# A change to a kernel

A Trainium2 kernel in Tile for eight cores. Each change is traced through the code before it is run; then its result is given, and at the end why.

## The inputs

From the reference program:

~~~python
kernel_name = 'mk_adj_ffn_d1_adj_r2_b35186'
~~~

The reference program's inputs, by name, type and shape, before any split over the cores:

~~~text
x: bfloat16 [10000, 128]
adj: bfloat16 [10000, 10000]
L0_gnn_item_feat: bfloat16 [10000, 128]
L0_gnn_W_item: bfloat16 [128, 128]
L0_gnn_b_item: bfloat16 [128]
L0_gnn_W_user: bfloat16 [128, 128]
L0_gnn_b_user: bfloat16 [128]
L0_ffn_Wg: bfloat16 [128, 8]
L0_ffn_bg: bfloat16 [8]
L0_ffn_bias: bfloat16 [8]
L0_ffn_W1: bfloat16 [8, 128, 256]
L0_ffn_b1: bfloat16 [8, 256]
L0_ffn_W2: bfloat16 [8, 256, 128]
L0_ffn_b2: bfloat16 [8, 128]
~~~

## The kernel

This version passes the check below.

~~~python
from contextlib import ExitStack
import concourse.tile as tile
from concourse import bass, mybir
from concourse.expressions import smax
from concourse.libnrt import CoreAddress, get_dma_mask_from_physical, logical_to_physical_core_id
BF = mybir.dt.bfloat16
F32 = mybir.dt.float32
U32 = mybir.dt.uint32
ACTF = mybir.ActivationFunctionType
ALU = mybir.AluOpType
POOL = mybir.EngineType.Pool
R = 1264
PRE = 112
QW = 2496
Q3 = 8720
N = 10000
EPS = 1e-5
GROUPS = [[0, 1], [2, 3], [4, 5], [6, 7], [8], [9]]
UNITS = [(0, 10), (10, 10), (20, 10), (30, 10)]
def input_shard_spec():
    return {}
def kernel(tc, ins, outs):
    import numpy as np
    nc = tc.nc
    adj, x, F = ins["adj"], ins["x"], ins["L0_gnn_item_feat"]
    out = outs[0]
    pid = nc.sync.partition_id()
    rowN = nc.sync.snap(pid * R, min_val=0, max_val=7 * R)
    rowP = nc.sync.snap(smax(pid * R - PRE, 0), min_val=0, max_val=7 * R - PRE)
    pid_a = nc.scalar.partition_id()
    rowA = nc.scalar.snap(pid_a * R, min_val=0, max_val=7 * R)
    rowPA = nc.scalar.snap(smax(pid_a * R - PRE, 0), min_val=0, max_val=7 * R - PRE)
    with ExitStack() as es:
        cpool = es.enter_context(tc.sbuf_pool(name="const", bufs=1))
        apool = es.enter_context(tc.sbuf_pool(name="adjp", bufs=6))
        tpool = es.enter_context(tc.sbuf_pool(name="tp", bufs=6))
        wpool = es.enter_context(tc.sbuf_pool(name="work", bufs=3))
        ps_g = es.enter_context(tc.psum_pool(name="psg", bufs=2))
        ps_h = es.enter_context(tc.psum_pool(name="psh", bufs=2))
        ps_y = es.enter_context(tc.psum_pool(name="psy", bufs=2))
        ps_m = es.enter_context(tc.psum_pool(name="psm", bufs=2))
        es.enter_context(tc.manual_schedule())
        def C(shape, dt, name):
            return cpool.tile(shape, dt, name=name)
        id_d = nc.inline_tensor(np.eye(128, dtype=mybir.dt.np(BF)), name="ident_d")
        io_d = nc.inline_tensor(np.tile(np.arange(8, dtype=np.float32), (128, 1)), name="iota_d")
        ident = C([128, 128], BF, "ident")
        iota = C([128, 8], F32, "iota")
        xt = C([128, 10, 128], BF, "xt")
        w2 = C([128, 2, 128], BF, "w2")
        ft = C([128, 40, 260], BF, "ft")
        bi = C([128, 128], BF, "bi")
        bu = C([1, 128], BF, "bu")
        ones = C([1, 128], BF, "ones")
        zer = C([128, 130], BF, "zer")
        brow = C([8, 256], BF, "brow")
        b2 = C([8, 128], BF, "b2")
        wg = C([128, 8], BF, "wg")
        gb2 = C([128, 2, 8], BF, "gb2")
        gb = C([128, 8], F32, "gb")
        W1 = C([128, 8, 256], BF, "W1")
        W2 = C([128, 8, 256], BF, "W2")
        at9 = [C([128, 4, 1280], BF, f"at9{c}") for c in range(2)]
        mhalf = C([128, 10], F32, "mhalf")
        nc.gpsimd.memset(mhalf[:], -0.5)
        nc.vector.memset(ft[:, :, 0:2], 1.0)
        nc.vector.memset(ft[:, :, 258:260], 1.0)
        nc.vector.memset(ones[:], 1.0)
        nc.vector.memset(zer[:], 0.0)
        recv = [C([128, 7, len(g) * 128], BF, f"recv{i}") for i, g in enumerate(GROUPS)]
        def urows(t):
            if t < 8:
                return (rowN + (t // 2) * 256 + t % 2, 2, 128)
            return (rowN + 1024, 1, 128) if t == 8 else (rowP, 1, 128)
        nc.scalar.dma_start(out=ident[:], in_=id_d[:, :])
        nc.scalar.dma_start(out=w2[:, 0, :], in_=ins["L0_gnn_W_item"][:, :])
        nc.scalar.dma_start(out=w2[:, 1, :], in_=ins["L0_gnn_W_user"][:, :])
        def load_f(q):
            b0, nb = UNITS[q]
            for a in range(4):
                n = 9 if (q == 3 and a < 3) else nb
                c0 = a * QW + b0 * 64 if (a < 3 or b0 < 20) else Q3 + (b0 - 20) * 64
                nc.sync.dma_start(out=ft[32 * a:32 * a + 32, b0:b0 + n, 2:258],
                                    in_=F[c0:c0 + n * 64, :].rearrange("(b i t) d -> i b (t d)", i=32, t=2))
            if b0 == 20:
                nc.gpsimd.memset(ft[96:120, 20, :], 0.0)
        chunks = {}
        def load_part(t, c, o, w):
            if (t, c) not in chunks:
                chunks[t, c] = apool.tile([128, 4, 1280], BF, name="at") if t < 9 else at9[c]
            at = chunks[t, c]
            r0, step, cnt = urows(t)
            for a in range(4):
                n = min(w, (1216 if (c == 1 and a < 3) else 1280) - o)
                c0 = o + (a * QW + c * 1280 if (a < 3 or c == 0) else Q3)
                src = adj[bass.ds(r0, 128, step=step) if step > 1 else bass.ds(r0, 128), c0:c0 + n]
                nc.sync.dma_start(out=at[32 * a:32 * a + 32, :, o:o + n], in_=src.rearrange("(n u) j -> u n j", u=32))
        def load_chunk(t, c):
            if t in (0, 9):
                for o in (0, 640):
                    load_part(t, c, o, 640)
            else:
                load_part(t, c, 0, 1280)
        load_part(0, 0, 0, 640)
        load_f(0)
        load_part(0, 0, 640, 640)
        for k in range(4):
            nc.scalar.dma_start(out=xt[:, 2 * k:2 * k + 2, :], in_=x[bass.ds(rowA + 256 * k, 256), :].rearrange("(p j) d -> p j d", j=2))
        nc.scalar.dma_start(out=xt[:, 8, :], in_=x[bass.ds(rowA + 1024, 128), :])
        nc.scalar.dma_start(out=xt[:, 9, :], in_=x[bass.ds(rowPA, 128), :])
        load_f(1)
        load_part(0, 1, 0, 640)
        load_f(2)
        load_part(0, 1, 640, 640)
        load_f(3)
        load_chunk(1, 0)
        load_chunk(1, 1)
        nc.gpsimd.dma_start(out=bi[:], in_=ins["L0_gnn_b_item"][None, :].broadcast_to([128, 128]))
        nc.gpsimd.dma_start(out=bu[:], in_=ins["L0_gnn_b_user"][None, :])
        nc.gpsimd.dma_start(out=wg[:], in_=ins["L0_ffn_Wg"][:, :])
        nc.gpsimd.dma_start(out=gb2[:, 0, :], in_=ins["L0_ffn_bg"][None, :].broadcast_to([128, 8]))
        nc.gpsimd.dma_start(out=gb2[:, 1, :], in_=ins["L0_ffn_bias"][None, :].broadcast_to([128, 8]))
        nc.gpsimd.dma_start(out=iota[:], in_=io_d[:, :])
        nc.gpsimd.dma_start(out=brow[:], in_=ins["L0_ffn_b1"][:, :])
        nc.gpsimd.dma_start(out=b2[:], in_=ins["L0_ffn_b2"][:, :])
        WT = C([128, 2, 128], BF, "WT")
        p = ps_m.tile([128, 2, 128], BF, name="m_ps")
        for i in range(2):
            nc.tensor.transpose(p[:, i, :], w2[:, i, :], ident[:])
        nc.scalar.copy(out=WT[:], in_=p[:])
        b1T = C([128, 2, 8], F32, "b1T")
        xnT = C([128, 10, 128], BF, "xnT")
        def norm_stats(src, js, tag):
            nt = len(js)
            st = wpool.tile([128, nt, 6], F32, name=f"st{tag}")
            mv = wpool.tile([128, nt, 2], F32, name=f"mv{tag}")
            for i, j in enumerate(js):
                nc.vector.bn_stats(out=st[:, i, :], in_=src(j))
            for i in range(nt):
                nc.vector.bn_aggr(out=mv[:, i, :], in_=st[:, i, :])
            rs = wpool.tile([128, nt, 2], F32, name=f"rs{tag}")
            nc.gpsimd.tensor_scalar(out=mv[:, :, 1:2], in0=mv[:, :, 1:2], scalar1=EPS, scalar2=None, op0=ALU.add)
            nc.gpsimd.tensor_tensor(out=rs[:, :, 0:1], in0=mv[:, :, 1:2], in1=mhalf[:, 0:nt].unsqueeze(2), op=ALU.pow)
            nc.gpsimd.tensor_scalar(out=mv[:, :, 0:1], in0=mv[:, :, 0:1], scalar1=-1.0, scalar2=None, op0=ALU.mult)
            nc.gpsimd.tensor_tensor(out=rs[:, :, 1:2], in0=mv[:, :, 0:1], in1=rs[:, :, 0:1], op=ALU.mult)
            return rs
        def normalise(src, js, rs, tag):
            xn = wpool.tile([128, len(js), 128], BF, name=f"xn{tag}")
            for i, j in enumerate(js):
                nc.scalar.activation(out=xn[:, i, :], in_=src(j), func=ACTF.Identity, bias=rs[:, i, 1:2], scale=rs[:, i, 0:1])
            return xn
        def transpose_tiles(xn, n, dst):
            p = ps_m.tile([128, n, 128], BF, name="m_ps")
            for q in range(n):
                nc.tensor.transpose(p[:, q, :], xn[:, q, :], ident[:])
            nc.scalar.copy(out=dst, in_=p[:])
        def ln1_stages():
            st = []
            for js in ([0, 1, 2, 3], [4, 5, 6, 7], [8, 9]):
                d = {}
                def a(js=js, d=d):
                    d["rs"] = norm_stats(lambda j: xt[:, j, :], js, "a")
                    d["xn"] = normalise(lambda j: xt[:, j, :], js, d["rs"], "a")
                def b(js=js, d=d):
                    transpose_tiles(d["xn"], len(js), xnT[:, js[0]:js[-1] + 1, :])
                st += [a, b]
            def c():
                p = ps_m.tile([128, 2, 8], BF, name="m_ps")
                for k in range(2):
                    nc.tensor.transpose(p[:, k, :], brow[:, k:256:2], ident[0:8, 0:8])
                nc.scalar.copy(out=b1T[:], in_=p[:])
                nc.vector.tensor_add(out=gb[:], in0=gb2[:, 0, :], in1=gb2[:, 1, :])
            return st + [c]
        cc = es.enter_context(tc.collective(replica_groups=[list(range(8))], shared_outs=[r[:] for r in recv], sems=len(GROUPS)))
        Ts = {}
        def transposes(t, q):
            at = chunks[t, q // 2]
            T = tpool.tile([128, 10, 4, 64], BF, name="T")
            s = (q % 2) * 640
            nb = 9 if q == 3 else 10
            nc.vector.transpose(T[:, 0:nb].rearrange("p b n u -> p n b u").bitcast(U32),
                                at[:, :, s:s + nb * 64].rearrange("p n (b u) -> p n b u", u=64).bitcast(U32))
            if q == 3:
                nc.vector.transpose(T[96:128, 9].bitcast(U32), at[96:128, :, 1216:1280].bitcast(U32))
            Ts[t, q] = T
        Gs = {}
        def matmuls(t, q, half):
            T = Ts[t, q]
            if q == 0 and half == 0:
                Gs[t] = ps_g.tile([128, 130], F32, name="G")
                nc.tensor.matmul(Gs[t][:], lhsT=zer[:, 0:128], rhs=zer[:], start=True, stop=False)
            G = Gs[t]
            for b in range(5 * half, 5 * half + 5):
                p0 = 96 if (q == 3 and b == 9) else 0
                v = T[p0:128, b].rearrange("p n (u t) -> p (n u) t", t=2)
                last = q == 3 and b == 9
                nc.tensor.matmul(G[:, 0:129], lhsT=v[:, :, 0], rhs=ft[p0:128, 10 * q + b, 1:130], start=False, stop=False)
                nc.tensor.matmul(G[:, 1:130], lhsT=v[:, :, 1], rhs=ft[p0:128, 10 * q + b, 130:259], start=False, stop=last)
        gsum = {}
        def drain(t):
            gt = wpool.tile([128, 128], BF, name=f"gt{t % 2}")
            nc.scalar.copy(out=gt[:], in_=Gs[t][:, 1:129])
            s = wpool.tile([128, 1], F32, name=f"s{t % 2}")
            j2 = wpool.tile([128, 2], F32, name=f"sj{t % 2}")
            nc.scalar.activation(out=j2[:], in_=Gs[t][:, 0:130:129], func=ACTF.Copy, accum_out=s[:])
            gsum[t] = (gt, s)
        sent = {}
        def store(g, home, tgt):
            total = sum(bin(get_dma_mask_from_physical(logical_to_physical_core_id(home[0] + q, home[1]), tgt)).count("1") for q in range(1, 8))
            cc.wait_inc(cc.sems[g], total, acquire=[recv[g][:]])
            if g < 4:
                store_rows(R + 256 * g, 7, 256, recv[g][:])
            elif g == 4:
                store_rows(R + 1024, 7, 128, recv[g][:])
            else:
                store_rows(R - PRE, 7, 128, recv[g][0:PRE])
        def store_rows(r0, n, w, src):
            base = out[r0:N, :]
            dst = bass.AP(base.tensor, base.offset, [[w, src.shape[0]], [R * 128, n], [1, w]])
            nc.gpsimd.dma_start(out=dst, in_=src)
        def exchange(g, o):
            sent[g] = o
            for arm in tc.SwitchCoreId([POOL], n=128):
                r = arm.logical % 8
                home = arm.logical - r
                tgt = logical_to_physical_core_id(home, arm.node_id_4)
                if r:
                    peer = CoreAddress.from_physical(tgt)
                    mask = get_dma_mask_from_physical(arm.pa.phys, tgt)
                    cc.remote_dma(recv[g][:, r - 1, :], o[:].rearrange("p j d -> p (j d)"), remote_sem=cc.sems[g],
                                  pid=peer.pnc, routing_id=peer.rid, dma_engine_mask=mask)
                else:
                    if g == 0:
                        cc.wait_entry_barrier(synchronizes=[recv[0][:]])
                    if g < 4:
                        nc.gpsimd.dma_start(out=out[256 * g:256 * g + 256, :].rearrange("(p j) d -> p j d", j=2), in_=o[:])
                    elif g == 4:
                        nc.gpsimd.dma_start(out=out[1024:1152, :], in_=o[:, 0, :])
                    for q in ([g - 1] if 0 < g < 5 else [4, 5] if g == 5 else []):
                        store(q, (home, arm.node_id_4), tgt)
        def post_stages(g, final):
            js = GROUPS[g]
            nt = len(js)
            U = nt * 128
            d = {}
            W = wpool.tile
            def p1():
                p = ps_m.tile([128, nt, 128], BF, name="m_ps")
                for i, t in enumerate(js):
                    nc.tensor.transpose(p[:, i, :], gsum[t][0][:], ident[:])
                d["gT"] = W([128, nt, 128], BF, name="gT")
                nc.scalar.copy(out=d["gT"][:], in_=p[:])
            def p2():
                p = ps_m.tile([128, nt, 128], F32, name="m_ps")
                z = W([128, nt, 128], F32, name="z")
                d["x1"] = W([128, nt, 128], F32, name="x1")
                for i, t in enumerate(js):
                    nc.tensor.matmul(p[:, i, :], lhsT=xnT[:, t, :], rhs=WT[:, 1, :], start=True, stop=False)
                    nc.tensor.matmul(p[:, i, :], lhsT=ones[:], rhs=bu[:], start=False, stop=False)
                    nc.tensor.matmul(p[:, i, :], lhsT=d["gT"][:, i, :], rhs=WT[:, 0, :], start=False, stop=True)
                for i, t in enumerate(js):
                    nc.vector.scalar_tensor_tensor(out=z[:, i, :], in0=bi[:], scalar=gsum[t][1][:, 0:1], in1=p[:, i, :], op0=ALU.mult, op1=ALU.add)
                nc.vector.scalar_tensor_tensor(out=d["x1"][:], in0=z[:], scalar=0.0, in1=xt[:, js[0]:js[-1] + 1, :], op0=ALU.max, op1=ALU.add)
            def p3():
                src = lambda i: d["x1"][:, i, :]
                rs = norm_stats(src, list(range(nt)), "b")
                d["xn2"] = normalise(src, list(range(nt)), rs, "b")
            def p4():
                d["xT2"] = W([128, nt, 128], BF, name="xT2")
                transpose_tiles(d["xn2"], nt, d["xT2"][:])
            def p5():
                p = ps_m.tile([128, nt, 8], F32, name="m_ps")
                for i in range(nt):
                    nc.tensor.matmul(p[:, i, :], lhsT=d["xT2"][:, i, :], rhs=wg[:], start=True, stop=True)
                L = W([128, nt, 8], F32, name="L")
                nc.vector.tensor_tensor(out=L[:], in0=p[:], in1=gb[:].unsqueeze(1).broadcast_to([128, nt, 8]), op=ALU.add)
                M8 = d["M8"] = W([128, nt, 8], F32, name="M8")
                I8 = d["I8"] = W([128, nt, 8], U32, name="I8")
                for i in range(nt):
                    nc.vector.max(out=M8[:, i, :], in_=L[:, i, :])
                    nc.vector.max_index(out=I8[:, i, :], in_max=M8[:, i, :], in_values=L[:, i, :])
            def p6():
                M8, I8 = d["M8"], d["I8"]
                ev = nc.vector if final else nc.gpsimd
                ws = W([128, nt, 4], F32, name="ws")
                ev.tensor_sub(out=ws[:, :, 0:1], in0=M8[:, :, 1:2], in1=M8[:, :, 0:1])
                nc.scalar.activation(out=ws[:, :, 3:4], in_=ws[:, :, 0:1], func=ACTF.Sigmoid)
                nc.scalar.activation(out=ws[:, :, 2:3], in_=ws[:, :, 0:1], func=ACTF.Sigmoid, scale=-1.0)
                IF = W([128, nt, 2], F32, name="IF")
                nc.vector.tensor_copy(out=IF[:], in_=I8[:, :, 0:2])
                cb = W([128, 2, nt, 8], F32, name="cb")
                nc.vector.tensor_tensor(out=cb[:], in0=iota[:].unsqueeze(1).unsqueeze(1).broadcast_to([128, 2, nt, 8]),
                                        in1=IF[:].rearrange("p n q -> p q n").unsqueeze(3).broadcast_to([128, 2, nt, 8]), op=ALU.is_equal)
                ev.tensor_tensor(out=cb[:], in0=cb[:], in1=ws[:, :, 2:4].rearrange("p n q -> p q n").unsqueeze(3).broadcast_to([128, 2, nt, 8]), op=ALU.mult)
                c = d["c"] = W([128, nt, 8], F32, name="c")
                ev.tensor_add(out=c[:], in0=cb[:, 0], in1=cb[:, 1])
                d["cbf"] = W([128, nt, 8], BF, name="cbf")
                ev.tensor_copy(out=d["cbf"][:], in_=c[:])
            def p7():
                p = ps_m.tile([8, nt, 128], BF, name="m_ps")
                for i in range(nt):
                    nc.tensor.transpose(p[:, i, :], d["cbf"][:, i, :], ident[:])
                d["cT"] = W([8, nt, 128], BF, name="cT")
                nc.scalar.copy(out=d["cT"][:], in_=p[:])
            def p8():
                p = ps_m.tile([128, nt, 128], F32, name="m_ps")
                for i in range(nt):
                    nc.tensor.matmul(p[:, i, :], lhsT=d["cT"][:, i, :], rhs=b2[:], start=True, stop=True)
                nc.vector.tensor_tensor(out=d["x1"][:], in0=d["x1"][:], in1=p[:], op=ALU.add)
            def ex(e):
                def run():
                    if e < 8:
                        ph = ps_h.tile([128, 2, U], F32, name="ph")
                        h = W([128, 2, U], BF, name="h")
                        for k in range(2):
                            nc.tensor.matmul(ph[:, k, :], lhsT=W1[:, e, k:256:2], rhs=d["xT2"][:].rearrange("p j u -> p (j u)"), start=True, stop=True)
                        for k in range(2):
                            nc.scalar.activation(out=h[:, k, :], in_=ph[:, k, :], func=ACTF.Relu, bias=b1T[:, k, e:e + 1], scale=1.0)
                        d["h", e] = h
                    if e > 0:
                        f = e - 1
                        h = d["h", f]
                        py = ps_y.tile([128, nt, 128], F32, name="py")
                        for i in range(nt):
                            for k in range(2):
                                nc.tensor.matmul(py[:, i, :], lhsT=h[:, k, 128 * i:128 * i + 128], rhs=W2[:, f, 128 * k:128 * k + 128], start=(k == 0), stop=(k == 1))
                        for i in range(nt):
                            c = d["c"][:, i, f:f + 1]
                            if final:
                                nc.vector.scalar_tensor_tensor(out=(d["o"] if f == 7 else d["x1"])[:, i, :], in0=py[:, i, :], scalar=c,
                                                               in1=d["x1"][:, i, :], op0=ALU.mult, op1=ALU.add)
                            else:
                                nc.scalar.activation(out=d["ys"][:, f, i, :], in_=py[:, i, :], func=ACTF.Copy, scale=c)
                return run
            def fin():
                if not final:
                    ys = d["ys"]
                    for w in (4, 2, 1):
                        nc.gpsimd.tensor_add(out=ys[:, 0:w], in0=ys[:, 0:w], in1=ys[:, w:2 * w])
                    nc.gpsimd.tensor_add(out=d["o"][:], in0=d["x1"][:], in1=ys[:, 0])
            def send():
                exchange(g, d["o"])
            def p23():
                p2()
                p3()
            def p56():
                if not final:
                    d["ys"] = W([128, 8, nt, 128], BF, name="ys")
                d["o"] = W([128, nt, 128], BF, name="o")
                p5()
                p6()
            k = nt / 2
            st = [(p1, 0.07 * nt, 0.5), (p23, 0.2 * nt, 1.8 + 0.7 * nt), (p4, 0.07 * nt, 0.5), (p56, 0.05 * nt, 0.0),
                  (ex(0), 0.27 * k, 2.2), (p7, 0.07 * nt, 0.3), (ex(1), 0.54 * k, 0.4), (p8, 0.07 * nt, 0.4)]
            st += [(ex(e), 0.54 * k, 0.3 + 0.9 * k) for e in range(2, 9)]
            return st + [(fin, 0.0, 0.0), (send, 0.0, 0.0)]
        hus = [(t, q, h) for t in range(10) for q in range(4) for h in range(2)]
        loads = [(t, c) for t in range(2, 10) for c in range(2)]
        active = [[0.0, [(f, 0.2, 0.8) for f in ln1_stages()]]]
        transposes(0, 0)
        transposes(0, 1)
        now, nu = 0.0, 0
        since = 0
        while hus or active:
            ready = [a for a in active if a[0] <= now]
            if hus and (not ready or since == 0):
                t, q, h = hus.pop(0)
                u = 4 * t + q
                if h == 0:
                    if u % 2 == 0 and loads:
                        load_chunk(*loads.pop(0))
                    if u == 2:
                        nc.sync.dma_start(out=W1[:], in_=ins["L0_ffn_W1"][:, :, :].rearrange("e d h -> d e h"))
                        nc.sync.dma_start(out=W2[:], in_=ins["L0_ffn_W2"][:, :, :].rearrange("e (p c) d -> p e (c d)", c=2))
                    if u + 2 < 40:
                        transposes((u + 2) // 4, (u + 2) % 4)
                matmuls(t, q, h)
                now += 0.69
                since = 1
                if q == 3 and h == 1:
                    drain(t)
                    g = next(i for i, js in enumerate(GROUPS) if t in js)
                    if t == GROUPS[g][-1]:
                        active.append([now + 0.5, post_stages(g, g >= 4)])
            else:
                if not ready:
                    ready = [min(active, key=lambda a: a[0])]
                    now = ready[0][0]
                a = ready[0]
                f, cost, lat = a[1].pop(0)
                f()
                now += cost
                a[0] = now + lat
                since = 1 if cost < 0.3 else 0
                if not a[1]:
                    active.remove(a)
~~~

## The check

Each version is built for the chip and then run in the instruction-level simulator with its race detector on. The run must end, and the outputs must be finite and agree with the reference within bounds. A version can fail by a data race, a semaphore race, a deadlock, NaN or inf, wrong values, a read of memory that it has not written, or a refusal by the build. The simulator fills memory that was never written with NaN and refuses most reads of bytes that still belong to an earlier tile. Tile gives a tile its slot at its first write; tiles of one tag take their slots in the order in which the code first writes them, while other ready work may be reordered; a deadlock over slots is found when the kernel is built.

## Change 1, to the kernel above

~~~diff
--- before.py
+++ after.py
@@ -33,6 +33,7 @@
     with ExitStack() as es:
         cpool = es.enter_context(tc.sbuf_pool(name="const", bufs=1))
         apool = es.enter_context(tc.sbuf_pool(name="adjp", bufs=6))
+        epool = es.enter_context(tc.sbuf_pool(name="edge", bufs=4))
         tpool = es.enter_context(tc.sbuf_pool(name="tp", bufs=6))
         wpool = es.enter_context(tc.sbuf_pool(name="work", bufs=3))
         ps_g = es.enter_context(tc.psum_pool(name="psg", bufs=2))
@@ -60,11 +61,11 @@
         gb = C([128, 8], F32, "gb")
         W1 = C([128, 8, 256], BF, "W1")
         W2 = C([128, 8, 256], BF, "W2")
-        at9 = [C([128, 4, 1280], BF, f"at9{c}") for c in range(2)]
         mhalf = C([128, 10], F32, "mhalf")
         nc.gpsimd.memset(mhalf[:], -0.5)
         nc.vector.memset(ft[:, :, 0:2], 1.0)
         nc.vector.memset(ft[:, :, 258:260], 1.0)
+        nc.vector.memset(ft[96:120, 20, :], 0.0)
         nc.vector.memset(ones[:], 1.0)
         nc.vector.memset(zer[:], 0.0)
         recv = [C([128, 7, len(g) * 128], BF, f"recv{i}") for i, g in enumerate(GROUPS)]
@@ -80,39 +81,37 @@
             for a in range(4):
                 n = 9 if (q == 3 and a < 3) else nb
                 c0 = a * QW + b0 * 64 if (a < 3 or b0 < 20) else Q3 + (b0 - 20) * 64
-                nc.sync.dma_start(out=ft[32 * a:32 * a + 32, b0:b0 + n, 2:258],
-                                    in_=F[c0:c0 + n * 64, :].rearrange("(b i t) d -> i b (t d)", i=32, t=2))
-            if b0 == 20:
-                nc.gpsimd.memset(ft[96:120, 20, :], 0.0)
+                k = int(a == 3 and b0 == 20)
+                nc.sync.dma_start(out=ft[32 * a:32 * a + 32, b0 + k:b0 + n, 2:258],
+                                  in_=F[c0 + 64 * k:c0 + n * 64, :].rearrange("(b i t) d -> i b (t d)", i=32, t=2))
+                if k:
+                    nc.sync.dma_start(out=ft[120:128, b0, 2:258], in_=F[c0 + 48:c0 + 64, :].rearrange("(i t) d -> i (t d)", t=2))
         chunks = {}
-        def load_part(t, c, o, w):
-            if (t, c) not in chunks:
-                chunks[t, c] = apool.tile([128, 4, 1280], BF, name="at") if t < 9 else at9[c]
-            at = chunks[t, c]
+        def load_part(t, q, w):
+            at = apool.tile([128, 4, 1280], BF, name="at") if w == 2 else epool.tile([128, 4, 640], BF, name="ate")
             r0, step, cnt = urows(t)
+            for k in range(w):
+                chunks[t, q + k] = at[:, :, 640 * k:640 * k + 640]
             for a in range(4):
-                n = min(w, (1216 if (c == 1 and a < 3) else 1280) - o)
-                c0 = o + (a * QW + c * 1280 if (a < 3 or c == 0) else Q3)
+                n = w * 640 - (64 if (q + w == 4 and a < 3) else 0)
+                c0 = a * QW + q * 640 if (a < 3 or q < 2) else Q3 + (q - 2) * 640
                 src = adj[bass.ds(r0, 128, step=step) if step > 1 else bass.ds(r0, 128), c0:c0 + n]
-                nc.sync.dma_start(out=at[32 * a:32 * a + 32, :, o:o + n], in_=src.rearrange("(n u) j -> u n j", u=32))
+                nc.sync.dma_start(out=at[32 * a:32 * a + 32, :, 0:n], in_=src.rearrange("(n u) j -> u n j", u=32))
         def load_chunk(t, c):
             if t in (0, 9):
-                for o in (0, 640):
-                    load_part(t, c, o, 640)
+                load_part(t, 2 * c, 1)
+                load_part(t, 2 * c + 1, 1)
             else:
-                load_part(t, c, 0, 1280)
-        load_part(0, 0, 0, 640)
+                load_part(t, 2 * c, 2)
+        load_part(0, 0, 1)
         load_f(0)
-        load_part(0, 0, 640, 640)
         for k in range(4):
             nc.scalar.dma_start(out=xt[:, 2 * k:2 * k + 2, :], in_=x[bass.ds(rowA + 256 * k, 256), :].rearrange("(p j) d -> p j d", j=2))
         nc.scalar.dma_start(out=xt[:, 8, :], in_=x[bass.ds(rowA + 1024, 128), :])
         nc.scalar.dma_start(out=xt[:, 9, :], in_=x[bass.ds(rowPA, 128), :])
-        load_f(1)
-        load_part(0, 1, 0, 640)
-        load_f(2)
-        load_part(0, 1, 640, 640)
-        load_f(3)
+        for q in range(1, 4):
+            load_part(0, q, 1)
+            load_f(q)
         load_chunk(1, 0)
         load_chunk(1, 1)
         nc.gpsimd.dma_start(out=bi[:], in_=ins["L0_gnn_b_item"][None, :].broadcast_to([128, 128]))
@@ -160,28 +159,28 @@
                 d = {}
                 def a(js=js, d=d):
                     d["rs"] = norm_stats(lambda j: xt[:, j, :], js, "a")
+                def a2(js=js, d=d):
                     d["xn"] = normalise(lambda j: xt[:, j, :], js, d["rs"], "a")
                 def b(js=js, d=d):
                     transpose_tiles(d["xn"], len(js), xnT[:, js[0]:js[-1] + 1, :])
-                st += [a, b]
+                st += [(a, 0.0, 3.0), (a2, 0.0, 2.0), (b, 0.2, 0.5)]
             def c():
                 p = ps_m.tile([128, 2, 8], BF, name="m_ps")
                 for k in range(2):
                     nc.tensor.transpose(p[:, k, :], brow[:, k:256:2], ident[0:8, 0:8])
                 nc.scalar.copy(out=b1T[:], in_=p[:])
                 nc.vector.tensor_add(out=gb[:], in0=gb2[:, 0, :], in1=gb2[:, 1, :])
-            return st + [c]
+            return st + [(c, 0.1, 0.0)]
         cc = es.enter_context(tc.collective(replica_groups=[list(range(8))], shared_outs=[r[:] for r in recv], sems=len(GROUPS)))
         Ts = {}
         def transposes(t, q):
-            at = chunks[t, q // 2]
+            at = chunks[t, q]
             T = tpool.tile([128, 10, 4, 64], BF, name="T")
-            s = (q % 2) * 640
             nb = 9 if q == 3 else 10
             nc.vector.transpose(T[:, 0:nb].rearrange("p b n u -> p n b u").bitcast(U32),
-                                at[:, :, s:s + nb * 64].rearrange("p n (b u) -> p n b u", u=64).bitcast(U32))
+                                at[:, :, 0:nb * 64].rearrange("p n (b u) -> p n b u", u=64).bitcast(U32))
             if q == 3:
-                nc.vector.transpose(T[96:128, 9].bitcast(U32), at[96:128, :, 1216:1280].bitcast(U32))
+                nc.vector.transpose(T[96:128, 9].bitcast(U32), at[96:128, :, 576:640].bitcast(U32))
             Ts[t, q] = T
         Gs = {}
         def matmuls(t, q, half):
@@ -261,10 +260,10 @@
                 for i, t in enumerate(js):
                     nc.vector.scalar_tensor_tensor(out=z[:, i, :], in0=bi[:], scalar=gsum[t][1][:, 0:1], in1=p[:, i, :], op0=ALU.mult, op1=ALU.add)
                 nc.vector.scalar_tensor_tensor(out=d["x1"][:], in0=z[:], scalar=0.0, in1=xt[:, js[0]:js[-1] + 1, :], op0=ALU.max, op1=ALU.add)
-            def p3():
-                src = lambda i: d["x1"][:, i, :]
-                rs = norm_stats(src, list(range(nt)), "b")
-                d["xn2"] = normalise(src, list(range(nt)), rs, "b")
+            def p3a():
+                d["rs"] = norm_stats(lambda i: d["x1"][:, i, :], list(range(nt)), "b")
+            def p3b():
+                d["xn2"] = normalise(lambda i: d["x1"][:, i, :], list(range(nt)), d["rs"], "b")
             def p4():
                 d["xT2"] = W([128, nt, 128], BF, name="xT2")
                 transpose_tiles(d["xn2"], nt, d["xT2"][:])
@@ -279,18 +278,20 @@
                 for i in range(nt):
                     nc.vector.max(out=M8[:, i, :], in_=L[:, i, :])
                     nc.vector.max_index(out=I8[:, i, :], in_max=M8[:, i, :], in_values=L[:, i, :])
-            def p6():
+            def p6a():
                 M8, I8 = d["M8"], d["I8"]
+                ws = d["ws"] = W([128, nt, 4], F32, name="ws")
+                nc.vector.tensor_sub(out=ws[:, :, 0:1], in0=M8[:, :, 1:2], in1=M8[:, :, 0:1])
+                IF = W([128, nt, 2], F32, name="IF")
+                nc.vector.tensor_copy(out=IF[:], in_=I8[:, :, 0:2])
+                cb = d["cb"] = W([128, 2, nt, 8], F32, name="cb")
+                nc.vector.tensor_tensor(out=cb[:], in0=iota[:].unsqueeze(1).unsqueeze(1).broadcast_to([128, 2, nt, 8]),
+                                        in1=IF[:].rearrange("p n q -> p q n").unsqueeze(3).broadcast_to([128, 2, nt, 8]), op=ALU.is_equal)
+            def p6b():
                 ev = nc.vector if final else nc.gpsimd
-                ws = W([128, nt, 4], F32, name="ws")
-                ev.tensor_sub(out=ws[:, :, 0:1], in0=M8[:, :, 1:2], in1=M8[:, :, 0:1])
+                ws, cb = d["ws"], d["cb"]
                 nc.scalar.activation(out=ws[:, :, 3:4], in_=ws[:, :, 0:1], func=ACTF.Sigmoid)
                 nc.scalar.activation(out=ws[:, :, 2:3], in_=ws[:, :, 0:1], func=ACTF.Sigmoid, scale=-1.0)
-                IF = W([128, nt, 2], F32, name="IF")
-                nc.vector.tensor_copy(out=IF[:], in_=I8[:, :, 0:2])
-                cb = W([128, 2, nt, 8], F32, name="cb")
-                nc.vector.tensor_tensor(out=cb[:], in0=iota[:].unsqueeze(1).unsqueeze(1).broadcast_to([128, 2, nt, 8]),
-                                        in1=IF[:].rearrange("p n q -> p q n").unsqueeze(3).broadcast_to([128, 2, nt, 8]), op=ALU.is_equal)
                 ev.tensor_tensor(out=cb[:], in0=cb[:], in1=ws[:, :, 2:4].rearrange("p n q -> p q n").unsqueeze(3).broadcast_to([128, 2, nt, 8]), op=ALU.mult)
                 c = d["c"] = W([128, nt, 8], F32, name="c")
                 ev.tensor_add(out=c[:], in0=cb[:, 0], in1=cb[:, 1])
@@ -340,23 +341,23 @@
                     nc.gpsimd.tensor_add(out=d["o"][:], in0=d["x1"][:], in1=ys[:, 0])
             def send():
                 exchange(g, d["o"])
-            def p23():
-                p2()
-                p3()
             def p56():
                 if not final:
                     d["ys"] = W([128, 8, nt, 128], BF, name="ys")
                 d["o"] = W([128, nt, 128], BF, name="o")
                 p5()
-                p6()
+                p6a()
+            def p23():
+                p2()
+                p3a()
             k = nt / 2
-            st = [(p1, 0.07 * nt, 0.5), (p23, 0.2 * nt, 1.8 + 0.7 * nt), (p4, 0.07 * nt, 0.5), (p56, 0.05 * nt, 0.0),
-                  (ex(0), 0.27 * k, 2.2), (p7, 0.07 * nt, 0.3), (ex(1), 0.54 * k, 0.4), (p8, 0.07 * nt, 0.4)]
+            st = [(p1, 0.07 * nt, 0.5), (p23, 0.2 * nt, 1.8 + 0.6 * nt), (p3b, 0.0, 0.3 + 0.39 * nt), (p4, 0.07 * nt, 0.5), (p56, 0.05 * nt, 0.0),
+                  (ex(0), 0.27 * k, 0.8), (p6b, 0.0, 1.2), (p7, 0.07 * nt, 0.3), (ex(1), 0.54 * k, 0.4), (p8, 0.07 * nt, 0.4)]
             st += [(ex(e), 0.54 * k, 0.3 + 0.9 * k) for e in range(2, 9)]
             return st + [(fin, 0.0, 0.0), (send, 0.0, 0.0)]
         hus = [(t, q, h) for t in range(10) for q in range(4) for h in range(2)]
         loads = [(t, c) for t in range(2, 10) for c in range(2)]
-        active = [[0.0, [(f, 0.2, 0.8) for f in ln1_stages()]]]
+        active = [[1.0, ln1_stages()]]
         transposes(0, 0)
         transposes(0, 1)
         now, nu = 0.0, 0
~~~

### Trace

1. The hunks, in order.
   - `epool` is added, tag `ate`, 4 slots of [128, 4, 640] bf16; `at9` goes.
   - The zero fill of `ft[96:120, 20, :]` moves from gpsimd after the loads to vector before them, and the fourth-quarter load of `load_f(2)` is split in two.
   - `load_part` takes (t, q, w) and stores views in `chunks[t, q]`.
   - The prologue loads are reordered.
   - `ln1_stages` splits each `a` into `a` and `a2`, and carries its own costs and delays.
   - `transposes` reads `chunks[t, q]`.
   - `p3` becomes `p3a`/`p3b`; `p6` becomes `p6a`/`p6b`; the subtract goes to vector.
   - The stage list gets new delays; `active` starts at 1.0 with the `ln1_stages()` list.

2. Space. `at9` held 2 × 4 × 1280 × 2 = 20480 bytes per partition; `epool` holds 4 × 4 × 640 × 2 = 20480. There is no growth.

3. Are the padding rows of `ft` still right? For a=3, b0=20, `c0` is 8720 and k=1. One DMA fills blocks 21..29 from F rows 8784..9999, nine blocks of 64. The other fills partitions 120..127 of block 20 from rows 8768..8783, 16 rows as 8 pairs. The first 20 blocks of this quarter end at 7488 + 1280 = 8768, so no row is lost or counted twice. The vector memset zeroes rows 96..119 of block 20, and neither DMA writes those bytes. It also clears their ones columns, as the old fill did. Rows 120..127 keep the ones from the earlier memsets. This closes.

4. Are the adjacency pieces right? q=3, w=1, a<3: n = 576, columns a·2496 + 1920 up to a·2496 + 2496. For a=3: 9360..9999. For w=2 at q=2: n = 1216 for a<3, 1280 for a=3, whose columns are 8720..9999. The view for q=3 is `at[:, :, 640:1280]`; the transpose reads 0..575 of it on all partitions and 576..639 only on 96..127, which were loaded. No unwritten tail is read.

5. Can the `ate` slots block? Tile 0 takes all four; tile 9's four come from the last two pops of `loads`. The pop for (9, 0) is the 15th, at u = 28, and `transposes(0, ·)` was written long before. Those reads free the slots with no circular wait.

6. Among the tags held longer: `ws`, `cb` now live from `p6a` to `p6b`, `rsb` from `p3a` to `p3b`, each with 3 slots. Four groups would have to be open between those stages for trouble; groups arrive every 16 half-units (over 11 units of time), while the held spans are about 1 to 3. This closes.

7. `nc.vector.tensor_sub` on `M8` columns works on SBUF f32 tiles in the same quadrant, which is legal for VectorE.

8. Stage order. The constants `gb` and `b1T` are written only in `c`: `nc.scalar.copy(out=b1T[:], in_=p[:])` and `nc.vector.tensor_add(out=gb[:], ...)`. `c` is last in the layer-norm list. Is it still issued before `p5`, which has `in1=gb[:]`, and `ex(0)`, which has `bias=b1T[:, k, e:e + 1]`? The old list had seven stages at cost 0.2 and delay 0.8, about 1.0 each, ended well before group 0 opened. The new one has delays of 3.0, 2.0, 0.5 three times over, about 17 in all. The loop needs running by hand.

9. The loop, with L the layer-norm entry and P the post entry of group 0 (nt = 2, k = 1):
   - Half-units 1, 2: now 1.38. L `a`, next at 4.38.
   - Half-units 3..7: now 4.83. `a2`, next at 6.83.
   - 8..10: 6.90. `b`, now 7.10, next at 7.60.
   - 11: 7.79. Second `a`, next at 10.79.
   - 12..16: 11.24. Half-unit 16 ends tile 1, so P is appended at 11.74. L `a2` runs, next at 13.24.
   - 17: 11.93. P `p1`, now 12.07, next at 12.57.
   - 18: 12.76. P `p23` costs 0.4, now 13.16, next at 13.16 + 3.0 = 16.16. It reads `xnT` tiles 0 and 1, written by the first `b`; this read is covered.
   - 19: 13.85. L second `b`, now 14.05, next at 14.55.
   - 20: 14.74. L third `a`, next at 17.74.
   - 21..23: 16.81. P `p3b`, next at 16.81 + 1.08 = 17.89.
   - 24, 25: at 17.50 neither is ready; at 18.19 both are. L is first in `active`: third `a2`, cost 0, next at 20.19. `since` is 1, so P `p4` follows, now 18.33, next at 18.83.
   - 26: 19.02. L waits until 20.19. P is ready: `p56`, now 19.12, next at 19.12.
   - `since` is 1 (cost 0.1) and P is ready at once: `ex(0)`, now 19.39.

10. At that point L still has its third `b` and `c` to run. So `p5` of group 0 is written out with `in1=gb[:]` before any instruction has written `gb`, and `ex(0)` with `bias=b1T[...]` before any has written `b1T`. Could another line have written them? `gb` and `b1T` come from `C(...)` with no memset and no DMA; the gpsimd loads fill `gb2` and `brow`, not these. Does dependency tracking save it? A dependency needs an earlier writer; the `tensor_add` in `c` comes later in the code and can only be ordered after the read. The kernel is under `manual_schedule`, so the written order stands.

11. The margin is not fine: `p56` is issued at 19.02 while `c` cannot come before 20.19 plus the third `b` and its 0.5. Rounding in `now` does not alter it.

12. Weighing. The loads, the slots, the space and the splits hold up. The one fault is certain on every schedule, since Python's trace order fixes it: group 0's gate adds `gb` unwritten, and `gb` has no slot yet at that moment because its first write is later. The expected first failure is a read of memory never written; NaN in the logits would only be its consequence.

Verdict before the run: it reads memory that it has not written, or goes out of bounds (chance of passing: 4 in 100).

### Result

The version read memory that it had not written, or went out of bounds.

~~~text
concourse.bass_interp.WorkerFailure: Worker process crashed during simulation: 1 (exit code 1), 2 (exit code 1), 3 (exit code 1), 4 (exit code 1), 5 (exit code 1), 6 (exit code 1), 7 (exit code 1), 8 (exit code 1)
Worker 1 raised RuntimeError: Attempt to read data for sbuf tensor b1T_225 (id: 36) accessed memory that's uninitialized
(The other workers' errors are in this exception's `raised`, and on stderr.)
~~~

## Trying a fix

Steps 8 to 10 found it. Worker 1's `b1T_225` is the `b1T` of step 10: `ex(0)` reads it before `c` writes it. `gb` in `p5` has the same fault. `c` must precede group 0's gate; after the first `b` leaves the layer-norm splits intact.

~~~diff
--- before.py
+++ after.py
@@ -171,5 +171,5 @@
                 nc.scalar.copy(out=b1T[:], in_=p[:])
                 nc.vector.tensor_add(out=gb[:], in0=gb2[:, 0, :], in1=gb2[:, 1, :])
-            return st + [(c, 0.1, 0.0)]
+            return st[:3] + [(c, 0.1, 0.0)] + st[3:]
         cc = es.enter_context(tc.collective(replica_groups=[list(range(8))], shared_outs=[r[:] for r in recv], sems=len(GROUPS)))
         Ts = {}
~~~

`c` now follows the first `b`: after half-unit 11, at 7.79, before group 0 opens after half-unit 16. Both `gb` and `b1T` are then written before `p5` and `ex(0)`. The second `b` still comes near 14, ahead of group 2. Later stages shift by at most small amounts; the remaining risk is an interleaving that holds too many `h` slots, or a hidden fault after the first read. Chance of passing: 90 in 100.

The patched version passed the check.

The pass confirms that writing `c` after the first `b` is enough; the patched version was not run on a chip. It cures the fault: both constants gain writers ahead of their readers, and every split and delay stays. It gives up only the late place of `c`, so the `brow` transposes are emitted sooner. By the same reading, `c` at the head of the list would also come before both reads, but that version was not run.

## Why change 1 failed

The rule, from the check's text and the message, is that a version can fail by a read of never-written bytes, as here by the read of `b1T`. Under `manual_schedule` a stage that writes shared constants must be emitted before the stages that read them. The earlier kernel was protected by its seven layer-norm stages of 0.2 and 0.8, finished before group 0 opened.

A chip would be harmed: both reads precede the writes in the emitted order, so group 0 takes whatever bytes lie there as gate bias and as expert 0's bias.

The trace in hindsight. The forecast before the first run was right by the true cause. Steps 8 to 10 decided it; the loop numbers recount exactly, and the patched version's pass bears them out.

Step 3 is false: "from F rows 8784..9999, nine blocks of 64". Nine blocks end at 8720 + 640 = 9360, so rows 8784..9359.

Step 6 is false: "groups arrive every 16 half-units". Groups `[8]` and `[9]` each come after 8, at least 5.5 units; the slots still suffice.

Step 12 put `gb` forward as the failing read, whereas the printed worker stopped on the expert bias. Scalar likely reached its read before Vector reached the gate add. Its "no slot yet" follows the check's rule that a slot is given at the first write, but the message does not confirm it: the build went through, and the simulator reported an uninitialized read. Only worker 1's error is printed, so what the others stopped on stays open.

To carry over. When a change to a hand-driven issue loop splits stages or alters their delays, rerun the loop's clock and check that the stage writing shared constants is still emitted before the first stage that reads them.
